# A change to a kernel

A Trainium2 kernel in raw Bass. Each change is traced through the code before it is run; then its result is given, and at the end why.

## The inputs

From the reference program:

~~~python
kernel_name = 'mk_gnn_preln_d2_gnn_r32_f0a046'
~~~

The reference program's inputs, by name, type and shape:

~~~text
x: float32 [3125, 128]
src: int32 [53125]
dst: int32 [53125]
L0_gnn_enc_w1: float32 [128, 128]
L0_gnn_enc_b1: float32 [128]
L0_gnn_enc_w2: float32 [128, 128]
L0_gnn_enc_b2: float32 [128]
L0_gnn_conv_w: float32 [5, 128, 128]
L0_gnn_gru_wih: float32 [384, 128]
L0_gnn_gru_whh: float32 [384, 128]
L0_gnn_gru_bih: float32 [384]
L0_gnn_gru_bhh: float32 [384]
L0_gnn_dec_w1: float32 [128, 128]
L0_gnn_dec_b1: float32 [128]
L0_gnn_dec_w2: float32 [128, 128]
L0_gnn_dec_b2: float32 [128]
L1_gnn_W1: float32 [256, 128]
L1_gnn_b1: float32 [256]
L1_gnn_W2: float32 [128, 256]
L1_gnn_b2: float32 [128]
~~~

## The kernel

This version passes the check below. Parts that the changes do not touch are left out, as marked.

~~~python
import concourse.bass as bass
from concourse import mybir
from contextlib import ExitStack
def gnn_kernel(nc, x, src, dst, enc_w1T, enc_b1, enc_w2T, enc_b2, conv_wT, gru_wihT, gru_whhT,
               gru_bih, gru_bhh, dec_w1T, dec_b1, dec_w2T, dec_b2, l1_w1T, l1_b1, l1_w2T, l1_b2, out):
    F32, F16, BF16, I32 = mybir.dt.float32, mybir.dt.float16, mybir.dt.bfloat16, mybir.dt.int32
    FP8 = mybir.dt.float8e3
    ALU, ACT, AX = mybir.AluOpType, mybir.ActivationFunctionType, mybir.AxisListType
    N, F = x.shape
    E = src.shape[0]
    L = conv_wT.shape[0]
    G = 3 * F
    HID = l1_w1T.shape[1]
    P = 125
    T = N // P
    assert T * P == N
    W = 4
    KW = 7
    PW = 112
    assert KW * PW * W >= N
    DP = (N + W - 1) // W * W
    NW = DP // W
    RL = 17
    NR = E // RL
    assert NR * RL == E
    SL = 128
    TR = (E - SL) // RL + 2
    NS = NR // P
    assert NS * P == NR
    J = 14
    GW = [5, 5, 4]
    NBT = KW * PW // J
    BL = 4
    BANKS = 3
    assert sum(GW) == J and PW % J == 0 and NBT % BL == 0 and BL * len(GW) % BANKS == 0
    TOP = 4096.0
    assert TOP > KW * PW * W
    LIMIT = 1000.0
    MAGIC = 12582912.0
    TC = 4
    CH = [(t, min(TC, T - t)) for t in range(0, T, TC)]
    NC = len(CH)
    NORMS = [(0, 4), (4, NC)]
# ... lines 44 to 46 left out
    table = nc.dram_tensor("edge_table", (TR, 2 * SL), I32, kind="Internal").ap()
    comb_dram = nc.dram_tensor("comb_scratch", (L, F, G), F32, kind="Internal").ap()
    ctx = ExitStack()
    with ctx:
        def sb(name, shape, dt):
            return ctx.enter_context(nc.sbuf_tensor(name, shape, dt))
        def sem(name):
            return ctx.enter_context(nc.semaphore(name))
        def carve(region, at, shape, dt):
            size = {F32: 4, I32: 4, F16: 2, BF16: 2}[dt]
            n = size
            for s in shape[1:]:
                n *= s
            v = region[0:shape[0], at:at + n].bitcast(dt)
            if len(shape) == 3:
                v = v.rearrange("p (a b) -> p a b", a=shape[1])
            if len(shape) == 4:
                v = v.rearrange("p (a b c) -> p a b c", a=shape[1], b=shape[2])
            return v
        AT = sb("AT", [128, T * DP], FP8)
        CT = sb("CT", [128, T * N + 3], FP8)
        HT = sb("HT", [128, N], F32)
        H16 = sb("H16", [128, 2, T, 2, F], F16)
        AT3 = AT[:, :].rearrange("p (t d) -> p t d", t=T)
# ... lines 71 to 97 left out
        PS = [ctx.enter_context(nc.psum_tensor(f"PS{i}", [128, 512], F32)) for i in range(8)]
        o = [0]
        def early(shape, dt):
            size = {F32: 4, I32: 4, F16: 2, BF16: 2}[dt]
            n = size
            for s in shape[1:]:
                n *= s
            v = carve(CT, o[0], shape, dt)
            o[0] += (n + 31) // 32 * 32
            return v
# ... lines 108 to 132 left out
        combS = early([128, L, G], F32)
        assert o[0] <= T * N, o[0]
        p2 = [0]
        def late(shape, dt):
            size = {F32: 4, I32: 4, F16: 2, BF16: 2}[dt]
            n = size
            for d in shape[1:]:
                n *= d
            v = carve(AT, p2[0], shape, dt)
            p2[0] += (n + 31) // 32 * 32
            return v
        w1 = late([128, HID], F32)
        w2 = late([128, HID // F, F], F32)
        l1b2 = late([128, F], F32)
        onesL = late([128, 128], F32)
        dinvB = late([128, N], F32)
        U32 = late([P, T, F], F32)
        OUT = late([P, T, F], F32)
        V16 = H16[:, 0, :, :, :]
        Z16 = late([P, T, 2 * F], F16).rearrange("p t (h f) -> p t h f", h=2)
        assert p2[0] <= T * DP
        gp = [0, 0]
        def spare(r, shape, dt):
            n = 2 if dt == F16 else 4
            for d in shape[1:]:
                n *= d
            v = carve((AT, CT)[r], gp[r], shape, dt)
            gp[r] += (n + 31) // 32 * 32
            return v
        gH, gA, gB, gD, gH1, gH2 = [spare(0, [128, N], F32) for _ in range(6)]
        gX, gU = [spare(1, [P, T, F], F32) for _ in range(2)]
        EC = E // T
        ebuf = spare(1, [1, 2, EC], I32)
        genc1, genc2 = [spare(1, [128, F], F32) for _ in range(2)]
        gcw = spare(1, [128, G], F32)
        gw1 = spare(1, [128, HID], F32)
        gw2 = spare(1, [128, HID // F, F], F32)
        gb2 = spare(1, [128, 1], F32)
        assert gp[0] <= T * DP and gp[1] <= T * N
        AGG, RB, ZB, NB, IB, TB, CB = (0, 1), 2, 3, 4, 5, 6, 7
        NBLK = T * T
        NCG = (NBLK + 3) // 4
        AHEAD = 4
        ENC = 4 * (NC + 1)
        COMB = [ENC + 2 * l for l in range(L)]
        PART = {4 * g + 10: (0, g) for g in range(NC - 1)}
        PART.update({ENC + n: cg for n, cg in enumerate(
            [(1, 0), (1, 1), (0, NC - 1)] + [(1, g) for g in range(2, NC)]
            + [(c, g) for c in range(2, AHEAD) for g in range(NC)])})
        assert max(PART) < NBT and len(PART) == AHEAD * NC
        EA, EC1, EC2, EB = 1, 6, 7, 0
        WBANK = (RB, ZB, NB)
        agg_bank = lambda q: PS[(IB, TB, CB)[q] if q < AHEAD - 1 else AGG[q % 2]]
        CPS = 8
        SPOT = [11, 14, 16, 19, 21, 24]
        CHOST = [q for q in range(AHEAD, L * NC) if 0 < q % NC < NC - 1]
        cgroups = lambda q: ([m for m in range(CPS * CHOST.index(q), CPS * CHOST.index(q) + CPS) if m < NCG]
                             if q in CHOST else [])
        table_loaded = sem("table_loaded"); samples_loaded = sem("samples_loaded")
        row_len_set = sem("row_len_set"); window_starts = sem("window_starts")
        compares_ready = sem("compares_ready"); samples_counted = sem("samples_counted")
        rows_found = sem("rows_found")
        rows_gathered = [sem(f"rows_gathered{k}") for k in range(KW)]
        keys_ready = sem("keys_ready"); keys_transposed = sem("keys_transposed")
        keys_copied = sem("keys_copied"); onehot_iotas = sem("onehot_iotas")
        onehots_ready = sem("onehots_ready"); windows_counted = sem("windows_counted")
        window_bank_free = sem("window_bank_free")
        ident_set = sem("ident_set"); ident16_set = sem("ident16_set"); gate_biases = sem("gate_biases")
        mhalf_set = sem("mhalf_set"); weights_loaded = sem("weights_loaded")
        weights2_loaded = sem("weights2_loaded"); x_loaded = sem("x_loaded"); x_reloaded = sem("x_reloaded")
        late_ones_set = sem("late_ones_set")
        variances_ready = sem("variances_ready"); roots_ready = sem("roots_ready")
        tile_normalized = sem("tile_normalized"); scales2_ready = sem("scales2_ready")
        x_transposed = sem("x_transposed"); x_copied = sem("x_copied"); enc1_product = sem("enc1_product")
        enc1_relu = sem("enc1_relu"); enc2_product = sem("enc2_product"); state_encoded = sem("state_encoded")
        encoded_transposed = sem("encoded_transposed"); encoded_copied = sem("encoded_copied")
        encoded_hi = sem("encoded_hi"); encoded_lo = sem("encoded_lo")
        comb_product = sem("comb_product"); comb_copied = sem("comb_copied"); comb_stored = sem("comb_stored")
        comb_loaded = [sem("comb_loaded0"), sem("comb_loaded1")]
        sum_ready = sem("sum_ready"); sum_copied = sem("sum_copied"); hidden_product = sem("hidden_product")
        reset_product = sem("reset_product"); update_product = sem("update_product")
        input_product = sem("input_product"); reset_gate = sem("reset_gate"); update_gate = sem("update_gate")
        new_gate = sem("new_gate"); reset_hidden = sem("reset_hidden"); new_input = sem("new_input")
        state_ready = sem("state_ready"); state_transposed = sem("state_transposed"); state_hi = sem("state_hi")
        state_lo = sem("state_lo")
        blocks_ready = sem("blocks_ready"); degree_summed = sem("degree_summed")
        blocks_copied = [sem("blocks_copied_vector"), sem("blocks_copied_scalar")]
# ... lines 220 to 251 left out
        def evac_block_group(eng, m):
            b0, nb = 4 * m, min(4, NBLK - 4 * m)
            eng.wait_ge(blocks_ready, m + 1)
            if 4 * m + nb > T * (T - 1):
                eng.wait_ge(degree_summed, T)
            if m < 2:
                eng.wait_ge(comb_stored, 16)
            o_, i_ = CT[0:P, b0 * P:(b0 + nb) * P], PS[CB][0:P, 0:nb * P]
            if m % 2 == 0:
                nc.vector.tensor_copy(o_, i_, saturate=False).then_inc(blocks_copied[0], 1)
            else:
                nc.scalar.activation(o_, i_, ACT.Copy, saturate=False).then_inc(blocks_copied[1], 1)
        def general_vector(dve):
            n = [0]
            def link(ins):
                n[0] += 1
                ins.then_inc(general_chain, 1)
                dve.wait_ge(general_chain, n[0])
            def norm(k):
                for t in range(T):
                    link(nc.vector.bn_stats(stat[0:P, 0, :], gX[:, t, :]))
                    link(nc.vector.bn_aggr(mv[0:P, t, :], stat[0:P, 0, :]))
                nc.vector.tensor_scalar(mv[0:P, :, 1], mv[0:P, :, 1], 1e-5, None, ALU.add).then_inc(gvariances_ready, 1)
                dve.wait_ge(groots_ready, k + 1)
                nc.vector.scalar_tensor_tensor(lnb[0:P, :], mv[0:P, :, 0], -1.0, lnsc[0:P, :], ALU.mult, ALU.mult
                                               ).then_inc(gnorm_ready, 1)
# ... lines 278 to 297 left out
            with dve.Fori(0, L) as l:
# ... lines 299 to 303 left out
                for c, (t0, nt) in enumerate(CH):
                    w = nt * P
                    H = gH[:, t0 * P:t0 * P + w]
# ... lines 307 to 309 left out
                    dve.wait_ge(gnew_input, l * (2 * NC) + (2 * c + 1))
                    nc.vector.tensor_tensor(rS[:, 0:w], PS[IB][:, 0:w], rS[:, 0:w], ALU.add).then_inc(gnew_input, 1)
                    dve.wait_ge(gnew_gate, l * (3 * NC) + (3 * c + 1))
                    nc.vector.tensor_tensor(H, H, nS[:, 0:w], ALU.subtract).then_inc(gnew_gate, 1)
# ... lines 314 to 317 left out
            dve.wait_ge(gstate_ready, L * NC)
            nc.vector.tensor_scalar(gH, gH, 0.0, None, ALU.max).then_inc(gstate_relu, 1)
            for c, (t0, nt) in enumerate(CH):
                y = yS[0:P, 0:nt * F].rearrange("p (t f) -> p t f", t=nt)
# ... lines 322 to 345 left out
            link(nc.vector.tensor_tensor(gA, gA, gD, ALU.mult))
            nc.vector.tensor_scalar(gA, gA, gb2[:, 0:1], None, ALU.add).then_inc(gsum2_ready, 1)
            for c, (t0, nt) in enumerate(CH):
                dve.wait_ge(gsum2_transposed, c + 1)
# ... lines 350 to 352 left out
        def general_tensor(pe):
            def to_features(k):
                for c, (t0, nt) in enumerate(CH):
                    pe.wait_ge(gtile_normalized, k * T + t0 + nt)
                    if k * NC + c >= 1:
                        pe.wait_ge(gnormal_copied, k * NC + c)
                    for j in range(nt):
                        last = nc.tensor.transpose(PS[TB][:, j * P:(j + 1) * P], gU[:, t0 + j, :], ident[0:P, 0:P])
                    last.then_inc(gnormal_transposed, 1)
# ... lines 362 to 370 left out
            with pe.Fori(0, L) as l:
                pe.wait_ge(glayer_weights, l * 16 + 16)
                pe.wait_ge(gsum_ready, l * 2 + 2)
                for c, (t0, nt) in enumerate(CH):
                    w = nt * P
                    H, A = gH[:, t0 * P:t0 * P + w], gA[:, t0 * P:t0 * P + w]
# ... lines 377 to 381 left out
                    nc.tensor.matmul(PS[NB][:, 0:w], whh[:, 2 * F:G], H, start=True, stop=True)
                    nc.tensor.matmul(PS[IB][:, 0:w], gcw[:, 2 * F:G], A, start=True, stop=True).then_inc(ggate_products, 1)
            pe.wait_ge(gstate_relu, 1)
            for c, (t0, nt) in enumerate(CH):
# ... lines 386 to 417 left out
        def general_scalar(act):
            def normalized(k):
                act.wait_ge(gnorm_ready, k + 1)
                if k:
                    act.wait_ge(gnormal_transposed, NC)
                for t in range(T):
                    nc.scalar.activation(gU[:, t, :], gX[:, t, :], ACT.Relu, bias=lnb[0:P, t:t + 1],
                                         scale=lnsc[0:P, t:t + 1]).then_inc(gtile_normalized, 1)
                for c, (t0, nt) in enumerate(CH):
                    act.wait_ge(gnormal_transposed, k * NC + c + 1)
                    nc.scalar.activation(gB[:, t0 * P:(t0 + nt) * P], PS[TB][:, 0:nt * P], ACT.Copy).then_inc(gnormal_copied, 1)
            normalized(0)
            for c, (t0, nt) in enumerate(CH):
# ... lines 431 to 461 left out
        def _(sp):
# ... lines 463 to 469 left out
            for d, v in ((enc1, enc_w1T), (enc2, enc_w2T), (convT, conv_wT.rearrange("l k m -> k l m")),
# ... lines 471 to 474 left out
                sp.dma_start(d, v).then_inc(weights_loaded, 16)
            sp.wait_ge(comb_copied, L)
            sp.dma_start(comb_dram.rearrange("l k m -> k l m"), combS).then_inc(comb_stored, 16)
            sp.wait_ge(comb_stored, 16)
            for l in range(L):
                if l >= 2:
                    sp.wait_ge(input_product, (l - 1) * NC)
                sp.dma_start(comb[:, l % 2, :], comb_dram[l, :, :]).then_inc(comb_loaded[l % 2], 16)
            sp.wait_ge(sum_ready, (L - 1) * NC)
            sp.dma_start(X32[0:P], x.rearrange("(t p) f -> p t f", p=P)).then_inc(x_reloaded, 16)
            sp.wait_ge(sum_ready, L * NC)
            sp.dma_start(w1, l1_w1T).then_inc(weights2_loaded, 16)
            sp.dma_start(w2, l1_w2T).then_inc(weights2_loaded, 16)
# ... lines 488 to 499 left out
                def edge_loads(first):
                    with sp.Fori(0, T) as k:
                        sp.wait_ge(gedges_used, first + k + 1)
                        sp.dma_start(ebuf[:, 0, :], src.rearrange("(k e) -> k e", e=EC)[bass.ds(k, 1), :]
                                     ).then_inc(gedges_loaded, 16)
                        sp.dma_start(ebuf[:, 1, :], dst.rearrange("(k e) -> k e", e=EC)[bass.ds(k, 1), :]
                                     ).then_inc(gedges_loaded, 16)
# ... lines 507 to 520 left out
        def _(pool):
# ... lines 522 to 552 left out
            for c, (t0, nt) in enumerate(CH):
# ... lines 554 to 557 left out
                pool.tensor_tensor(H16[0:P, 0, t0:t0 + nt, 1, :],
                                   yS[0:P, 0:nt * F].rearrange("p (t f) -> p t f", t=nt),
                                   H16[0:P, 0, t0:t0 + nt, 0, :], ALU.subtract).then_inc(encoded_lo, 1)
            pool.wait_ge(variances_ready, len(NORMS) + 1)
            pool.tensor_tensor(dinv[0:P, :], deg[0:P, :], mhalf[0:P, :], ALU.pow).then_inc(roots_ready, 1)
            def low_half(c):
                t0, nt = CH[c]
                pool.wait_ge(input2_hi, c + 1)
                pool.tensor_tensor(V16[0:P, t0:t0 + nt, 1, :], U32[:, t0:t0 + nt, :], V16[0:P, t0:t0 + nt, 0, :],
                                   ALU.subtract).then_inc(input2_lo, 1)
            for c, (t0, nt) in enumerate(CH):
                pool.wait_ge(variances_ready, len(NORMS) + 2 + c)
                pool.tensor_tensor(lnsc[0:P, t0:t0 + nt], mv[0:P, t0:t0 + nt, 1], mhalf[0:P, 0:nt], ALU.pow
                                   ).then_inc(roots_ready, 1)
                if c == NC - 5:
                    pool.wait_ge(sum_ready, L * NC)
                    pool.memset(onesL, 1.0).then_inc(late_ones_set, 1)
                    low_half(0)
# ... lines 576 to 586 left out
        def _(dve):
            n = [0]
            def link(ins):
                n[0] += 1
                ins.then_inc(vector_chain, 1)
                dve.wait_ge(vector_chain, n[0])
# ... lines 593 to 602 left out
            link(nc.vector.scalar_tensor_tensor(cnt, PS[1][0:PW, 0:KW], -1.0, cnt, ALU.add, ALU.add))
            nc.vector.tensor_scalar(idx, cnt, 0.0, float(TR - 1), ALU.max, ALU.min).then_inc(rows_found, 1)
            def norm_stats(t0, t1):
                for t in range(t0, t1):
                    last = nc.vector.bn_stats(stat[0:P, t - t0, :], X32[0:P, t, :])
                link(last)
                for t in range(t0, t1):
                    last = nc.vector.bn_aggr(mv[0:P, t, :], stat[0:P, t - t0, :])
                link(last)
            def first_norm(c0, c1):
                for t0, nt in CH[c0:c1]:
                    norm_stats(t0, t0 + nt)
                t0, t1 = CH[c0][0], CH[c1 - 1][0] + CH[c1 - 1][1]
                nc.vector.tensor_scalar(mv[0:P, t0:t1, 1], mv[0:P, t0:t1, 1], 1e-5, None, ALU.add).then_inc(variances_ready, 1)
            dve.wait_ge(x_loaded, 16)
            first_norm(*NORMS[0])
# ... lines 619 to 641 left out
            with dve.Fori(0, NBT // BL) as i:
                for k in range(BL):
                    dve.wait_ge(windows_counted, i * (BL * len(GW)) + (k + 1) * len(GW))
                    for oh, io, v, n_ in ((ohP, iotaP, pT, P), (ohK, iotaK, kT, W * T)):
                        last = nc.vector.tensor_tensor(
# ... lines 647 to 649 left out
            def decoder_bias(c):
                t0, nt = CH[c]
                dve.wait_ge(dec2_product, c + 1)
                y = yS[0:P, 0:nt * F].rearrange("p (t f) -> p t f", t=nt)
                nc.vector.tensor_tensor(y, PS[CB][0:P, 0:nt * F].rearrange("p (t f) -> p t f", t=nt),
                                        dec2b[0:P, :].unsqueeze(1).to_broadcast([P, nt, F]),
                                        ALU.add).then_inc(dec2_biased, 1)
            def decoded(c):
                t0, nt = CH[c]
                if c == 0:
                    dve.wait_ge(x_reloaded, 16)
                y = yS[0:P, 0:nt * F].rearrange("p (t f) -> p t f", t=nt)
                dve.wait_ge(sigmoid_ready, c + 1)
                link(nc.vector.tensor_tensor(X32[0:P, t0:t0 + nt, :], X32[0:P, t0:t0 + nt, :], y, ALU.add))
                norm_stats(t0, t0 + nt)
                nc.vector.tensor_scalar(mv[0:P, t0:t0 + nt, 1], mv[0:P, t0:t0 + nt, 1], 1e-5, None, ALU.add
                                        ).then_inc(variances_ready, 1)
            def norm_scales(c):
                t0, nt = CH[c]
                dve.wait_ge(roots_ready, len(NORMS) + 1 + c + 1)
                sc = lnsc[0:P, t0:t0 + nt]
                link(nc.vector.scalar_tensor_tensor(sc, dinv[0:P, t0:t0 + nt], S1, sc, ALU.mult, ALU.mult))
                nc.vector.scalar_tensor_tensor(lnb[0:P, t0:t0 + nt], mv[0:P, t0:t0 + nt, 0], -1.0, sc,
                                               ALU.mult, ALU.mult).then_inc(scales2_ready, 1)
            def degrees():
                dve.wait_ge(degree_summed, T)
                link(nc.vector.tensor_reduce(chk[0:P, 0:1], deg[0:P, :], AX.X, ALU.add))
                nc.vector.tensor_scalar(deg[0:P, :], deg[0:P, :], 1.0, 1.0, ALU.add, ALU.max).then_inc(variances_ready, 1)
                dve.wait_ge(roots_ready, len(NORMS) + 1)
                link(nc.vector.tensor_scalar(dinvs[0:P, :], dinv[0:P, :], S0, None, ALU.mult))
            def high_half(c):
                t0, nt = CH[c]
                dve.wait_ge(input2_ready, t0 + nt)
                nc.vector.tensor_copy(V16[0:P, t0:t0 + nt, 0, :], U32[:, t0:t0 + nt, :]).then_inc(input2_hi, 1)
            def decoded_tail():
# ... lines 685 to 694 left out
                for c in range(NC + 2):
                    if c < NC:
# ... lines 697 to 701 left out
                        nc.vector.scalar_tensor_tensor(aggS[:, 0:w], PS[AGG[(c + 1) % 2]][:, 0:w], 1.0 / S1,
                                                       dinvB[:, n0:n0 + w], ALU.mult, ALU.mult).then_inc(sum1_scaled, 1)
                    if c >= 2:
                        t0, nt = CH[c - 2]
# ... lines 706 to 711 left out
                link(nc.vector.tensor_reduce(chk[0:P, 2:3], Z16[:, :, 0, :], AX.XY, ALU.max, apply_absolute_value=True))
                nc.vector.tensor_scalar(chk[0:P, 2:3], chk[0:P, 2:3], LIMIT * S0, None, ALU.is_gt).then_inc(check_ready, 1)
                dve.wait_ge(check_summed, 1)
                nc.vector.tensor_scalar(flag_f[:, 0:1], PS[RB][0:1, 0:1], float(E), None, ALU.not_equal)
# ... lines 716 to 730 left out
            link(nc.vector.memset(chk[:, :], 0.0))
            dve.wait_ge(encoded_lo, NC)
            link(nc.vector.tensor_reduce(chk[:, 1:2], HT[:, :], AX.X, ALU.max, apply_absolute_value=True))
            link(nc.vector.tensor_scalar(chk[:, 1:2], chk[:, 1:2], LIMIT, None, ALU.is_gt))
            for l in range(L):
                for c in range(NC + 2):
# ... lines 737 to 741 left out
                    if 1 <= c <= NC:
                        n0, w = CH[c - 1][0] * P, CH[c - 1][1] * P
                        H = HT[:, n0:n0 + w]
# ... lines 745 to 751 left out
                        dve.wait_ge(input_product, q)
                        nc.vector.tensor_tensor(rS[:, 0:w], PS[IB][:, 0:w], rS[:, 0:w], ALU.add).then_inc(new_input, 1)
                    if c >= 2 and l < L - 1:
                        t0, nt = CH[c - 2]
                        dve.wait_ge(state_hi, q - 1)
                        nc.vector.scalar_tensor_tensor(
                            H16[0:P, (l + 1) % 2, t0:t0 + nt, 1, :],
                            PS[TB][0:P, 0:nt * F].rearrange("p (t f) -> p t f", t=nt), S0,
                            H16[0:P, (l + 1) % 2, t0:t0 + nt, 0, :], ALU.mult, ALU.subtract).then_inc(state_lo, 1)
                    if 1 <= c <= NC:
                        dve.wait_ge(new_gate, q)
# ... lines 763 to 785 left out
        def _(pe):
# ... lines 787 to 801 left out
            def windows(b):
                pe.wait_ge(onehots_ready, b + 1)
                j = 0
                for g, gw in enumerate(GW):
                    n = b * len(GW) + g
                    pe.wait_ge(window_bank_free, n + 1)
                    for w in range(gw):
                        last = nc.tensor.matmul(PS[WBANK[n % BANKS]][0:P, w * W * T:(w + 1) * W * T],
                                                ohP[:, b % BL, :, j], ohK[:, b % BL, :, j], start=True, stop=True)
                        j += 1
                    last.then_inc(windows_counted, 1)
            def combine(l):
                pe.wait_ge(encoded_copied, NC)
                if l >= 1:
                    pe.wait_ge(comb_copied, l)
                nc.tensor.matmul(PS[EB][:, 0:G], convT[:, l, :], wih, start=True, stop=True).then_inc(comb_product, 1)
            def encoder(s, part):
                if part == 0 and s < NC:
                    t0, nt = CH[s]
                    pe.wait_ge(tile_normalized, t0 + nt)
                    if s >= 1:
                        pe.wait_ge(x_copied, s)
                    for j in range(nt):
                        last = nc.tensor.transpose(PS[EA][:, j * P:(j + 1) * P], X32[0:P, t0 + j, :], ident[0:P, 0:P])
                    last.then_inc(x_transposed, 1)
                if part == 1 and s >= 1:
                    w = CH[s - 1][1] * P
                    pe.wait_ge(enc1_relu, s)
                    if s >= 2:
                        pe.wait_ge(state_encoded, s - 1)
                    nc.tensor.matmul(PS[EC2][:, 0:w], enc2, rS[:, 0:w], start=True, stop=True).then_inc(enc2_product, 1)
                if part == 2 and s < NC:
                    w = CH[s][1] * P
                    pe.wait_ge(x_copied, s + 1)
                    if s == 0:
                        pe.wait_ge(weights_loaded, 14 * 16)
                    else:
                        pe.wait_ge(enc1_relu, s)
                    nc.tensor.matmul(PS[EC1][:, 0:w], enc1, aggS[:, 0:w], start=True, stop=True).then_inc(enc1_product, 1)
                if part == 3 and s >= 1:
                    t0, nt = CH[s - 1]
                    pe.wait_ge(state_encoded, s)
                    if s >= 2:
                        pe.wait_ge(encoded_copied, s - 1)
                    for j in range(nt):
                        last = nc.tensor.transpose(PS[EB][0:P, j * F:(j + 1) * F],
                                                   HT[:, (t0 + j) * P:(t0 + j + 1) * P], ident[:, :])
                    last.then_inc(encoded_transposed, 1)
            def aggregate(bank, w, n0, adj, halves, c, groups=(), loops=False, ready=None, between=None):
                m = list(groups)
                for t in range(T):
                    if between is not None and t % TC == 0:
                        between(t // TC)
                    if ready is not None and t % TC == 0:
                        pe.wait_ge(*ready(t // TC))
                    for h in range(2):
                        last = nc.tensor.matmul(bank[:, 0:w], halves[0:P, t, h, :], adj[0:P, t, n0:n0 + w],
                                                start=(t == 0 and h == 0), stop=(t == T - 1 and h == 1 and not loops))
                    if m and t in SPOT:
                        block_group(m.pop(0))
                if loops:
                    t0, nt = CH[c]
                    for j in range(nt):
                        for h in range(2):
                            last = nc.tensor.matmul(bank[:, j * P:(j + 1) * P], halves[0:P, t0 + j, h, :],
                                                    ident16[0:P, 0:P], start=False, stop=(j == nt - 1 and h == 1))
                return last
            def block_group(m):
                if m == 0:
                    pe.wait_ge(sum_copied, AHEAD - 1)
                else:
                    pe.wait_ge(blocks_copied[(m - 1) % 2], (m - 1) // 2 + 1)
                b0, nb = 4 * m, min(4, NBLK - 4 * m)
                for j in range(nb):
                    tr, tc = divmod(b0 + j, T)
                    last = nc.tensor.matmul(PS[CB][0:P, j * P:(j + 1) * P], AT3[0:P, tc, tr * P:(tr + 1) * P],
                                            ident16[0:P, 0:P], start=True, stop=True)
                last.then_inc(blocks_ready, 1)
            def gates(l, q, c, groups=()):
                n0, w = CH[c][0] * P, CH[c][1] * P
                H = HT[:, n0:n0 + w]
                cl = comb[:, l % 2, :]
                pe.wait_ge(reset_gate, q) if q else pe.wait_ge(window_bank_free, NBT * len(GW) + 1)
                nc.tensor.matmul(PS[RB][:, 0:w], whh[:, 0:F], H, start=True, stop=False)
                for m in groups[0:1]:
                    block_group(m)
                pe.wait_ge(update_gate, q) if q else pe.wait_ge(window_bank_free, NBT * len(GW) + 2)
                nc.tensor.matmul(PS[ZB][:, 0:w], whh[:, F:2 * F], H, start=True, stop=False)
                pe.wait_ge(reset_hidden, q) if q else pe.wait_ge(window_bank_free, NBT * len(GW) + 3)
                nc.tensor.matmul(PS[NB][:, 0:w], whh[:, 2 * F:G], H, start=True, stop=True).then_inc(hidden_product, 1)
                for m in groups[1:2]:
                    block_group(m)
                pe.wait_ge(sum_copied, q + 1)
                if c == 0:
                    pe.wait_ge(comb_loaded[l % 2], 16 * (l // 2 + 1))
                nc.tensor.matmul(PS[RB][:, 0:w], cl[:, 0:F], aggS[:, 0:w], start=False, stop=True).then_inc(reset_product, 1)
                nc.tensor.matmul(PS[ZB][:, 0:w], cl[:, F:2 * F], aggS[:, 0:w], start=False, stop=True).then_inc(update_product, 1)
                for m in groups[2:]:
                    block_group(m)
                pe.wait_ge(new_input, q) if q else None
                nc.tensor.matmul(PS[IB][:, 0:w], cl[:, 2 * F:G], aggS[:, 0:w], start=True, stop=True).then_inc(input_product, 1)
            def decode1(c):
                n0, w = CH[c][0] * P, CH[c][1] * P
                pe.wait_ge(state_ready, (L - 1) * NC + c + 1)
                if c == 0:
                    pe.wait_ge(state_lo, (L - 1) * NC)
                else:
                    pe.wait_ge(dec1_relu, c)
                nc.tensor.matmul(PS[TB][:, 0:w], dec1[:, :], HT[:, n0:n0 + w], start=True, stop=True).then_inc(dec1_product, 1)
            def decode2(c):
                t0, nt = CH[c]
                pe.wait_ge(dec1_relu, c + 1)
                if c == 0:
                    pe.wait_ge(blocks_copied[0], (NCG + 1) // 2)
                    pe.wait_ge(blocks_copied[1], NCG // 2)
                else:
                    pe.wait_ge(dec2_biased, c)
                for j in range(nt):
                    last = nc.tensor.matmul(PS[CB][0:P, j * F:(j + 1) * F], HT[:, (t0 + j) * P:(t0 + j + 1) * P],
                                            dec2[:, :], start=True, stop=True)
                last.then_inc(dec2_product, 1)
            def state_back(l, c):
                t0, nt = CH[c]
                q = l * NC + c
                pe.wait_ge(state_ready, q + 1)
                if q >= 1:
                    pe.wait_ge(state_lo, q)
                for j in range(nt):
                    last = nc.tensor.transpose(PS[TB][0:P, j * F:(j + 1) * F],
                                               HT[:, (t0 + j) * P:(t0 + j + 1) * P], ident[:, :])
                last.then_inc(state_transposed, 1)
            def last_chunks(l):
                def step(g):
                    if g == 2:
                        gates(l, (l + 1) * NC - 1, NC - 1)
                    if g == NC - 3:
                        state_back(l, NC - 2)
                    if g == NC - 2:
                        state_back(l, NC - 1)
                return step
            def aggregate_part(q, g):
                pe.wait_ge(encoded_lo, g + 1)
                t0, nt = CH[g]
                n0, w = CH[q][0] * P, CH[q][1] * P
                for t in range(t0, t0 + nt):
                    for h in range(2):
                        last = nc.tensor.matmul(agg_bank(q)[:, 0:w], H16[0:P, 0, t, h, :], AT3[0:P, t, n0:n0 + w],
                                                start=(t == 0 and h == 0), stop=(t == T - 1 and h == 1))
                if g == NC - 1:
                    last.then_inc(sum_ready, 1)
            for b in range(NBT):
                windows(b)
                if b < ENC:
                    encoder(*divmod(b, 4))
                if b in COMB:
                    combine(COMB.index(b))
                if b in PART:
                    aggregate_part(*PART[b])
            pe.wait_ge(ident16_set, 1)
            for l in range(L):
                for c in range(NC):
                    q = l * NC + c
                    if AHEAD <= q:
                        n0, w = CH[c][0] * P, CH[c][1] * P
                        if q >= 2:
                            pe.wait_ge(sum_copied, q - 1)
                        ready = between = None
                        if c == 0 and l >= 1:
                            ready = lambda g: (state_lo, (l - 1) * NC + g + 1)
                            between = last_chunks(l - 1)
                        aggregate(agg_bank(q), w, n0, AT3, H16[:, l % 2], c, cgroups(q)[0:len(SPOT)], ready=ready,
                                  between=between).then_inc(sum_ready, 1)
                    if 1 <= c <= NC:
                        gates(l, q - 1, c - 1, cgroups(q)[len(SPOT):])
                    if 2 <= c and l < L - 1:
                        state_back(l, c - 2)
                    if l == L - 1:
                        if 2 <= c:
                            decode1(c - 2)
                        if 3 <= c:
                            decode2(c - 3)
            def last_decodes(g):
                if g == 1:
                    gates(L - 1, L * NC - 1, NC - 1)
                if g == 2:
                    decode1(NC - 2)
                    decode2(NC - 3)
                if g == 3:
                    decode1(NC - 1)
                    decode2(NC - 2)
                if g == 4:
                    decode2(NC - 1)
                if g >= 2:
                    for c in range(2 * g - 4, min(2 * g - 2, NC)):
                        column_scales(c)
            def column_scales(c):
                t0, nt = CH[c]
                if c == 0:
                    pe.wait_ge(roots_ready, len(NORMS) + 1)
                    pe.wait_ge(update_gate, L * NC)
                if c >= 2:
                    pe.wait_ge(scales_copied, c - 1)
                for j in range(nt):
                    last = nc.tensor.matmul(PS[RB + c % 2][:, j * P:(j + 1) * P],
                                            dinv[0:P, t0 + j:t0 + j + 1].to_broadcast([P, 128]),
                                            ident[0:P, 0:P], start=True, stop=True)
                last.then_inc(scales_product, 1)
            def expand(c):
                w = CH[c][1] * P
                pe.wait_ge(sum1_scaled, c + 1)
                if c == 0:
                    pe.wait_ge(weights2_loaded, 48)
                    pe.wait_ge(scales_copied, NC)
                else:
                    pe.wait_ge(expand_relu, 2 * c)
                for k in range(HID // F):
                    nc.tensor.matmul(PS[RB + k][:, 0:w], w1[:, k * F:(k + 1) * F], aggS[:, 0:w],
                                     start=True, stop=True).then_inc(expand_product, 1)
            def project(c):
                nt = CH[c][1]
                pe.wait_ge(expand_relu, 2 * (c + 1))
                if c >= 1:
                    pe.wait_ge(projected_lo, c)
                for j in range(nt):
                    for k in range(HID // F):
                        last = nc.tensor.matmul(PS[IB][0:P, j * F:(j + 1) * F],
                                                (rS, zS)[k][:, j * P:(j + 1) * P], w2[:, k, :],
                                                start=(k == 0), stop=(k == 1))
                last.then_inc(project_product, 1)
            def last_projections(g):
                if g == 1:
                    expand(NC - 1)
                if g == 2:
                    project(NC - 2)
                if g == 4:
                    project(NC - 1)
            pe.wait_ge(sum_copied, L * NC - 1)
            for c in range(NC):
                n0, w = CH[c][0] * P, CH[c][1] * P
                if c >= 2:
                    pe.wait_ge(sum1_scaled, c - 1)
                if c == 1:
                    pe.wait_ge(sum_copied, L * NC)
                aggregate(PS[AGG[(c + 1) % 2]], w, n0, CT3, V16, c, loops=True,
                          ready=(lambda g: (input2_lo, g + 1)) if c == 0 else None,
                          between=last_decodes if c == 0 else None).then_inc(sum1_ready, 1)
                if c >= 1:
                    expand(c - 1)
                if c >= 2:
                    project(c - 2)
            for c in range(NC + 1):
# ... lines 1053 to 1057 left out
                if c < NC:
# ... lines 1059 to 1063 left out
                    aggregate(PS[AGG[c % 2]], w, n0, CT3, Z16, c, loops=True,
                              ready=(lambda g: (projected_lo, g + 1)) if c == 0 else None,
                              between=last_projections if c == 0 else None).then_inc(sum2_ready, 1)
                if c >= 1:
                    nt = CH[c - 1][1]
# ... lines 1069 to 1079 left out
        def _(act):
            def decode_sig(c):
                nt = CH[c][1]
                act.wait_ge(dec2_biased, c + 1)
                nc.scalar.activation(yS[0:P, 0:nt * F], yS[0:P, 0:nt * F], ACT.Sigmoid).then_inc(sigmoid_ready, 1)
            ndeg = [0]
            def degree(t):
                if ndeg[0] == 0:
                    act.wait_ge(comb_stored, 16)
                    act.wait_ge(window_bank_free, BANKS + NBT * len(GW))
                else:
                    act.wait_ge(degree_summed, ndeg[0])
                ndeg[0] += 1
                nc.scalar.activation(CT3[0:P, T - 1, :], AT3[0:P, t, 0:N], ACT.Copy, saturate=False,
                                     accum_out=deg[0:P, t:t + 1]).then_inc(degree_summed, 1)
            def column_scales(c):
                t0, nt = CH[c]
                act.wait_ge(scales_product, c + 1)
                if c == 0:
                    act.wait_ge(sum_ready, L * NC)
                nc.scalar.activation(dinvB[:, t0 * P:(t0 + nt) * P], PS[RB + c % 2][:, 0:nt * P], ACT.Copy
                                     ).then_inc(scales_copied, 1)
            def second_input(c):
                t0, nt = CH[c]
                if c == 0:
                    act.wait_ge(sum_ready, L * NC)
                act.wait_ge(scales2_ready, c + 1)
                for t in range(t0, t0 + nt):
                    nc.scalar.activation(U32[:, t, :], X32[0:P, t, :], ACT.Relu, bias=lnb[0:P, t:t + 1],
                                         scale=lnsc[0:P, t:t + 1]).then_inc(input2_ready, 1)
            def windows(b):
                for g in range(len(GW)):
                    n = b * len(GW) + g
                    w0 = b * J + sum(GW[:g])
                    gw = min(GW[g], NW - w0)
                    act.wait_ge(windows_counted, BL * len(GW) + n + 1)
                    nc.scalar.activation(
                        AT3[0:P, :, w0 * W:(w0 + gw) * W].rearrange("p t (w d) -> p w t d", w=gw),
                        PS[WBANK[n % BANKS]][0:P, 0:gw * W * T].rearrange("p (w t d) -> p w t d", w=gw, t=T),
                        ACT.Copy, saturate=False).then_inc(window_bank_free, 1)
            def encoder(s, part):
                if part == 0 and s < NC:
                    w = CH[s][1] * P
                    act.wait_ge(x_transposed, s + 1)
                    if s >= 1:
                        act.wait_ge(enc1_product, s)
                    nc.scalar.activation(aggS[:, 0:w], PS[EA][:, 0:w], ACT.Relu).then_inc(x_copied, 1)
                if part == 1 and s >= 1:
                    n0, w = CH[s - 1][0] * P, CH[s - 1][1] * P
                    act.wait_ge(enc2_product, s)
                    nc.scalar.activation(HT[:, n0:n0 + w], PS[EC2][:, 0:w], ACT.Identity, bias=bias[:, B_E2:B_E2 + 1]
                                         ).then_inc(state_encoded, 1)
                if part == 2 and s < NC:
                    w = CH[s][1] * P
                    act.wait_ge(enc1_product, s + 1)
                    if s == 0:
                        act.wait_ge(weights_loaded, 14 * 16)
                    else:
                        act.wait_ge(enc2_product, s)
                    nc.scalar.activation(rS[:, 0:w], PS[EC1][:, 0:w], ACT.Relu, bias=bias[:, B_E1:B_E1 + 1]
                                         ).then_inc(enc1_relu, 1)
                if part == 3 and s >= 1:
                    t0, nt = CH[s - 1]
                    act.wait_ge(encoded_transposed, s)
                    if s >= 2:
                        act.wait_ge(encoded_lo, s - 1)
                    nc.scalar.activation(yS[0:P, 0:nt * F], PS[EB][0:P, 0:nt * F], ACT.Copy, scale=S0).then_inc(encoded_copied, 1)
            act.wait_ge(keys_copied, 1)
            act.sem_inc(window_bank_free, BANKS)
            def aggregated(q):
                w = CH[q % NC][1] * P
                act.wait_ge(sum_ready, q + 1)
                if q >= 1:
                    act.wait_ge(input_product, q)
                nc.scalar.activation(aggS[:, 0:w], agg_bank(q)[:, 0:w], ACT.Copy, scale=1.0 / S0).then_inc(sum_copied, 1)
            for b in range(NBT):
                windows(b)
                if b < ENC:
                    encoder(*divmod(b, 4))
                if b in COMB:
                    act.wait_ge(comb_product, COMB.index(b) + 1)
                    nc.scalar.activation(combS[:, COMB.index(b), :], PS[EB][:, 0:G], ACT.Copy).then_inc(comb_copied, 1)
                if b == ENC + 4:
                    aggregated(0)
            act.wait_ge(gate_biases, 1)
            for l in range(L):
                for c in range(NC + 2):
                    q = l * NC + c
                    if c < NC:
                        for m in cgroups(q):
                            if m % 2 == 1:
                                evac_block_group(act, m)
                        if 0 <= q - 3 < T:
                            degree(q - 3)
                        if q >= 1:
                            aggregated(q)
                    if 1 <= c <= NC:
                        w = CH[c - 1][1] * P
                        act.wait_ge(reset_product, q)
                        if q >= 2:
                            act.wait_ge(new_gate, q - 1)
                        nc.scalar.activation(rS[:, 0:w], PS[RB][:, 0:w], ACT.Sigmoid, bias=bias[:, B_R:B_R + 1]
                                             ).then_inc(reset_gate, 1)
                        act.wait_ge(update_product, q)
                        if q >= 2:
                            act.wait_ge(state_ready, q - 1)
                        nc.scalar.activation(zS[:, 0:w], PS[ZB][:, 0:w], ACT.Sigmoid, bias=bias[:, B_Z:B_Z + 1]
                                             ).then_inc(update_gate, 1)
                    if l == L - 1 and NC - 1 <= c <= NC:
                        second_input(2 * (c - NC + 1))
                    if c >= 2 and l < L - 1:
                        t0, nt = CH[c - 2]
                        act.wait_ge(state_transposed, q - 1)
                        nc.scalar.activation(H16[0:P, (l + 1) % 2, t0:t0 + nt, 0, :],
                                             PS[TB][0:P, 0:nt * F].rearrange("p (t f) -> p t f", t=nt),
                                             ACT.Copy, scale=S0).then_inc(state_hi, 1)
                    if 1 <= c <= NC:
                        act.wait_ge(new_input, q)
                        nc.scalar.activation(nS[:, 0:w], rS[:, 0:w], ACT.Tanh, bias=bias[:, B_IN:B_IN + 1]
                                             ).then_inc(new_gate, 1)
                    if l == L - 1 and c == NC - 1:
                        second_input(1)
                    if l == L - 1 and c >= 2:
                        n0, w = CH[c - 2][0] * P, CH[c - 2][1] * P
                        act.wait_ge(dec1_product, c - 1)
                        nc.scalar.activation(HT[:, n0:n0 + w], PS[TB][:, 0:w], ACT.Relu, bias=bias[:, B_D1:B_D1 + 1]
                                             ).then_inc(dec1_relu, 1)
                    if l == L - 1 and c >= 3:
                        decode_sig(c - 3)
                    if l == L - 1 and c >= NC:
                        second_input(3 + c - NC)
                        for k in range(2 * (c - NC), 2 * (c - NC) + 2):
# ... lines 1212 to 1218 left out
            for c in range(1, NC + 2):
                if c <= NC:
                    w = CH[c - 1][1] * P
                    for k in range(HID // F):
# ... lines 1223 to 1225 left out
                        nc.scalar.activation((rS, zS)[k][:, 0:w], PS[RB + k][:, 0:w], ACT.Relu,
                                             bias=bias[:, B_L1 + k:B_L1 + k + 1]).then_inc(expand_relu, 1)
                if c >= 1 and c <= NC:
                    t0, nt = CH[c - 1]
                    act.wait_ge(project_product, c)
                    for j in range(nt):
                        last = nc.scalar.activation(Z16[:, t0 + j, 0, :], PS[IB][0:P, j * F:j * F + F], ACT.Copy,
                                                    scale=dinvs[0:P, t0 + j:t0 + j + 1])
                    last.then_inc(projected_hi, 1)
            for c in range(NC):
                w = CH[c][1] * P
                act.wait_ge(sum2_ready, c + 1)
                if c >= 1:
                    act.wait_ge(sum2_transposed, c)
                nc.scalar.activation(aggS[:, 0:w], PS[AGG[c % 2]][:, 0:w], ACT.Copy, scale=1.0 / S0
                                     ).then_inc(sum2_copied, 1)
            act.wait_ge(flag_ready, 1)
            with act.If(act.value_load(flag[0:1, 0:1], min_val=0, max_val=1000) > 0):
                general_scalar(act)
_IN = ['x', 'src', 'dst', 'enc_w1T', 'enc_b1', 'enc_w2T', 'enc_b2', 'conv_wT', 'gru_wihT', 'gru_whhT',
       'gru_bih', 'gru_bhh', 'dec_w1T', 'dec_b1', 'dec_w2T', 'dec_b2', 'l1_w1T', 'l1_b1', 'l1_w2T', 'l1_b2']
def layout(inputs):
# ... lines 1248 to 1252 left out
    H = g('gru_whh').shape[1]
# ... lines 1254 to 1265 left out
def kernel(**inputs):
    import numpy as np
    import concourse.bacc as bacc
    from concourse.bass_utils import run_bass_kernel_spmd
    nc = bacc.Bacc("TRN2", target_bir_lowering=False, num_devices=1)
    arrays = layout(inputs)
    args = [nc.dram_tensor(f"in_{n}", arrays[n].shape, mybir.dt.from_np(arrays[n].dtype),
                           kind="ExternalInput").ap() for n in _IN]
    out = nc.dram_tensor("out", inputs['x'].shape, mybir.dt.float32, kind="ExternalOutput").ap()
    gnn_kernel(nc, *args, out)
    r = run_bass_kernel_spmd(nc, [{f"in_{n}": arrays[n] for n in _IN}], core_ids=[0])
    return np.asarray(r.results[0]["out"])
~~~

## The check

Each version is built for the chip and then run in the instruction-level simulator with its race detector on. The run must end, and the outputs must be finite and agree with the reference within bounds. A version can fail by a data race, a semaphore race, a deadlock, NaN or inf, wrong values, a read of memory that it has not written, or a refusal by the build. The simulator fills memory that was never written with NaN and refuses most reads of bytes that still belong to an earlier tile.

## Change 1, to the kernel above

~~~diff
--- before.py
+++ after.py
@@ -172,20 +172,14 @@
         AGG, RB, ZB, NB, IB, TB, CB = (0, 1), 2, 3, 4, 5, 6, 7
         NBLK = T * T
         NCG = (NBLK + 3) // 4
-        AHEAD = 4
         ENC = 4 * (NC + 1)
         COMB = [ENC + 2 * l for l in range(L)]
-        PART = {4 * g + 10: (0, g) for g in range(NC - 1)}
-        PART.update({ENC + n: cg for n, cg in enumerate(
-            [(1, 0), (1, 1), (0, NC - 1)] + [(1, g) for g in range(2, NC)]
-            + [(c, g) for c in range(2, AHEAD) for g in range(NC)])})
-        assert max(PART) < NBT and len(PART) == AHEAD * NC
         EA, EC1, EC2, EB = 1, 6, 7, 0
         WBANK = (RB, ZB, NB)
-        agg_bank = lambda q: PS[(IB, TB, CB)[q] if q < AHEAD - 1 else AGG[q % 2]]
+        agg_bank = lambda q: PS[AGG[q % 2]]
         CPS = 8
         SPOT = [11, 14, 16, 19, 21, 24]
-        CHOST = [q for q in range(AHEAD, L * NC) if 0 < q % NC < NC - 1]
+        CHOST = [q for q in range(L * NC) if 0 < q % NC < NC - 1]
         cgroups = lambda q: ([m for m in range(CPS * CHOST.index(q), CPS * CHOST.index(q) + CPS) if m < NCG]
                              if q in CHOST else [])
         table_loaded = sem("table_loaded"); samples_loaded = sem("samples_loaded")
@@ -867,9 +861,7 @@
                                                     ident16[0:P, 0:P], start=False, stop=(j == nt - 1 and h == 1))
                 return last
             def block_group(m):
-                if m == 0:
-                    pe.wait_ge(sum_copied, AHEAD - 1)
-                else:
+                if m >= 1:
                     pe.wait_ge(blocks_copied[(m - 1) % 2], (m - 1) // 2 + 1)
                 b0, nb = 4 * m, min(4, NBLK - 4 * m)
                 for j in range(nb):
@@ -939,38 +931,29 @@
                     if g == NC - 2:
                         state_back(l, NC - 1)
                 return step
-            def aggregate_part(q, g):
-                pe.wait_ge(encoded_lo, g + 1)
-                t0, nt = CH[g]
-                n0, w = CH[q][0] * P, CH[q][1] * P
-                for t in range(t0, t0 + nt):
-                    for h in range(2):
-                        last = nc.tensor.matmul(agg_bank(q)[:, 0:w], H16[0:P, 0, t, h, :], AT3[0:P, t, n0:n0 + w],
-                                                start=(t == 0 and h == 0), stop=(t == T - 1 and h == 1))
-                if g == NC - 1:
-                    last.then_inc(sum_ready, 1)
             for b in range(NBT):
                 windows(b)
                 if b < ENC:
                     encoder(*divmod(b, 4))
                 if b in COMB:
                     combine(COMB.index(b))
-                if b in PART:
-                    aggregate_part(*PART[b])
             pe.wait_ge(ident16_set, 1)
+            pe.wait_ge(window_bank_free, BANKS + NBT * len(GW))
+            pe.wait_ge(comb_copied, L)
             for l in range(L):
                 for c in range(NC):
                     q = l * NC + c
-                    if AHEAD <= q:
-                        n0, w = CH[c][0] * P, CH[c][1] * P
-                        if q >= 2:
-                            pe.wait_ge(sum_copied, q - 1)
-                        ready = between = None
-                        if c == 0 and l >= 1:
-                            ready = lambda g: (state_lo, (l - 1) * NC + g + 1)
-                            between = last_chunks(l - 1)
-                        aggregate(agg_bank(q), w, n0, AT3, H16[:, l % 2], c, cgroups(q)[0:len(SPOT)], ready=ready,
-                                  between=between).then_inc(sum_ready, 1)
+                    n0, w = CH[c][0] * P, CH[c][1] * P
+                    if q >= 2:
+                        pe.wait_ge(sum_copied, q - 1)
+                    ready = between = None
+                    if q == 0:
+                        ready = lambda g: (encoded_lo, g + 1)
+                    elif c == 0:
+                        ready = lambda g: (state_lo, (l - 1) * NC + g + 1)
+                        between = last_chunks(l - 1)
+                    aggregate(agg_bank(q), w, n0, AT3, H16[:, l % 2], c, cgroups(q)[0:len(SPOT)], ready=ready,
+                              between=between).then_inc(sum_ready, 1)
                     if 1 <= c <= NC:
                         gates(l, q - 1, c - 1, cgroups(q)[len(SPOT):])
                     if 2 <= c and l < L - 1:
@@ -1159,8 +1142,6 @@
                 if b in COMB:
                     act.wait_ge(comb_product, COMB.index(b) + 1)
                     nc.scalar.activation(combS[:, COMB.index(b), :], PS[EB][:, 0:G], ACT.Copy).then_inc(comb_copied, 1)
-                if b == ENC + 4:
-                    aggregated(0)
             act.wait_ge(gate_biases, 1)
             for l in range(L):
                 for c in range(NC + 2):
@@ -1171,8 +1152,7 @@
                                 evac_block_group(act, m)
                         if 0 <= q - 3 < T:
                             degree(q - 3)
-                        if q >= 1:
-                            aggregated(q)
+                        aggregated(q)
                     if 1 <= c <= NC:
                         w = CH[c - 1][1] * P
                         act.wait_ge(reset_product, q)
~~~

### Trace

1. Hunks in order.
- Hunk 1 drops `AHEAD` and `PART`. `agg_bank` becomes `PS[AGG[q % 2]]`, that is banks 0 and 1. `CHOST` now ranges from q = 0 instead of q = 4, so `cgroups` moves every block group m to an earlier q.
- Hunk 2: `block_group(0)` loses its wait on `sum_copied`.
- Hunk 3 removes `aggregate_part`. PE gains waits on `window_bank_free` (BANKS + NBT*len(GW)) and on `comb_copied` (L). Every q now goes through `aggregate`, with q = 0 gated by `encoded_lo`.
- Hunk 4 drops ACT's `aggregated(0)` at b == ENC + 4.
- Hunk 5: ACT calls `aggregated(q)` for every q in the layer loop.

2. Sizes. `KW * PW * W` = 7*112*4 = 3136 >= N = 125*T, so T <= 25. The last `windows` trip (b = 55) has w0 up to 55*14 + 10 = 780, and `gw = min(GW[g], NW - w0)` must be positive, so NW >= 781 and N >= 3121. Hence T = 25, N = 3125, NW = 782. CH has six chunks of 4 and one of 1, so NC = 7. NBT = 56, ENC = 32, NBLK = 625, NCG = 157. The old CHOST had to hold 157 groups at 8 each, so 20 hosts. L = 4 gives 2 + 15 = 17 and L = 5 gives 22, so L >= 5.

3. Bank 0 for q = 0: is `EB` still being read? Its users are the encoder transposes and `combine`, and ACT evacuates the latter into `combS` with `comb_copied`. The new `pe.wait_ge(comb_copied, L)` closes this. ACT's last comb copy is at b = 32 + 2(L-1), inside its windows loop, and it does not depend on the layer loop, so this wait can be met.

4. Bank 1 for q = 1: `EA` was read by ACT with `x_copied`. Encoder part 2 on PE waits `x_copied, s + 1` up to 7. The bank is free.

5. The new wait on `window_bank_free` needs 3 + 168 = 171. ACT gives `sem_inc(window_bank_free, BANKS)` and then 56*3 increments, total 171. ACT reaches them without anything from the PE layer loop. The wait is satisfiable and orders all of AT before the aggregation.

6. Banks 5, 6 and 7 after losing the ahead sums. IB is first written in this phase by `gates` at q = 0 with no wait; the printed lines show no reader of bank 5 before it. TB = 6 was `EC1`, and PE waited `enc1_relu, s` to 7. CB = 7 was `EC2`, read by ACT under `state_encoded`; part 3 waits `state_encoded, s` to 7. So `block_group(0)` without its wait finds bank 7 read out, and it has no sum in that bank to protect any more.

7. Rotation of banks 0 and 1. At q = 2, `pe.wait_ge(sum_copied, q - 1)` asks for 1, the copy of sum 0 out of bank 0. At q = 3 it asks for 2, bank 1. A middle trip q = 20 asks for 19, which is the copy of sum 18. Each holds.

8. ACT `aggregated(0)` writes `aggS`, last read by `enc1` matmuls. ACT waited `enc1_product, s + 1` up to 7, so those reads are finished. `sum_copied` reaches 1 before `gates` at q = 0 asks for `sum_copied, q + 1`. That path agrees in count.

9. Blocks written to CT earlier, now from q = 1: can group 0 overwrite `combS` or one-hots? `evac_block_group` waits `comb_stored, 16` for m < 2, and `blocks_ready` comes from a PE matmul after all window matmuls; the PSUM and TensorE pages of the Trainium skill say matmuls complete in program order. Later groups follow through the `blocks_copied` chain in `block_group`. Other early buffers are declared in omitted lines and stay unjudged.

10. The other CT user is `degree`, which writes `CT3[0:P, T - 1, :]` as scratch, the bytes of blocks 600 to 624. The guard is `if 4 * m + nb > T * (T - 1): eng.wait_ge(degree_summed, T)`. For m = 149, 596 + 4 = 600 is not above 600. For m = 150, 604 > 600, so it waits for `degree_summed` >= 25. Which q hosts m = 150, and has ACT done 25 degrees by then?

11. ACT runs `if 0 <= q - 3 < T: degree(q - 3)`, after the evacuations of the same q. So degree 0 comes at q = 3, degree 24 at q = 27, one increment each.

12. Old hosts: 4, 5 (indices 0, 1), 8..12 (2..6), 15..19 (7..11), 22..26 (12..16), 29, 30, 31 (17, 18, 19). Group 150 has index 150 // 8 = 18, so q = 30, after q = 27. The guard could be met there.

13. New hosts: 1..5 (0..4), 8..12 (5..9), 15..19 (10..14), 22..26 (15..19). Index 18 is q = 25, holding m = 144..151. Index 19 is q = 26.

14. ACT at q = 25: it has run degrees 0..21, so `degree_summed` = 22. It enters `for m in cgroups(q): if m % 2 == 1: evac_block_group(act, m)` with 145, 147, 149, 151. For 151 it waits `blocks_ready, 152` and then `degree_summed, 25`. The lines that would raise the count from 22 to 25 are `degree(22)`, `degree(23)`, `degree(24)`, later on this same ACT queue at q = 25, 26, 27. ACT cannot pass.

15. Could another engine supply those increments? `degree_summed` is incremented only in the ACT function `degree`; the printed vector and tensor lines only wait on it. Group 150 is even and goes to the vector engine, which waits for 25 also. PE's `block_group(151)` waits `blocks_copied[0]` >= 76, the copy of 150, so `blocks_ready` stays at 151. ACT therefore already stops at `blocks_ready, 152`, with the cycle vector -> ACT degree -> PE -> vector. Both routes close on ACT, whatever the timing.

16. Weighing. The bank hand-overs and semaphore counts of the serialised sums hold on the printed lines. The moved host list puts groups 150 and 151 at q = 25, ahead of the 25th degree sum at q = 27. This is certain on every schedule. The remaining risk of an earlier fault lies in early CT buffers declared in left-out lines, for which no printed line gives evidence. The forecast is a deadlock in the fourth layer.

Verdict before the run: it deadlocks (chance of passing: 3 in 100).

### Result

The version deadlocked.

~~~text
DeadlockException: Deadlock detected!
simulate(): machine quiescent with 38 timeline(s) still parked — deadlock:
  core 0 I-1068: parked on SemWait { wait: SyncWait { sync_type: semaphore, id: 165, ant_name: Some("degree_summed"), wait_mode: sem_ge_imm, wait_value: Some(25), wait_reg: None }, receive_overhead_ns: 7 }
  core 0 I-320: parked on SemWait { wait: SyncWait { sync_type: semaphore, id: 130, ant_name: Some("variances_ready"), wait_mode: sem_ge_imm, wait_value: Some(3), wait_reg: None }, receive_overhead_ns: 35 }
[cut]
~~~

## Trying a fix

Step 15 found it: I-1068 in the cut message is parked on `degree_summed` for 25, the guard of group 150 or 151; the engine is not printed. `CHOST` from 0 set it off. Both groups must follow q = 27; starting hosts at 4 restores that and keeps all sums serial.

~~~diff
--- before.py
+++ after.py
@@ -180,5 +180,5 @@
         CPS = 8
         SPOT = [11, 14, 16, 19, 21, 24]
-        CHOST = [q for q in range(L * NC) if 0 < q % NC < NC - 1]
+        CHOST = [q for q in range(4, L * NC) if 0 < q % NC < NC - 1]
         cgroups = lambda q: ([m for m in range(CPS * CHOST.index(q), CPS * CHOST.index(q) + CPS) if m < NCG]
                              if q in CHOST else [])
~~~

Hosts become 4, 5, 8 to 12, 15 to 19, 22 to 26, then 29 onward. Index 18 is q = 30, so groups 150 and 151 come after the degree of q = 27. With L at least 5 there are 22 hosts for 157 groups, and index 19 at q = 31 takes the last five. The remaining risk is a hazard in the serialised first sums that the deadlock hid; their printed bank and count waits hold. Chance of passing: 88 in 100.

The patched version passed the check.

The run confirms that the start of the host list was the fault; the patched version was not run on a chip. The patch cures it and gives up block copies at q = 1 to 3. A start of 3, untried, puts index 18 at q = 29, also late enough. "group 150 or 151": group 151 stops earlier, at `blocks_ready` 152. The vector engine's `degrees()` waits for the same count of 25, and its call and vector's call for group 150 are in left-out lines. The parked wait is most likely that of group 150: ACT reaches `degree(24)` at q = 27 only after `new_input` 26, so in a version that passes `degrees()` must come after that increment on vector.

## Why change 1 failed

The deciding rule comes from the code: each queue is in order, and on ACT the missing increments stand behind a wait that needs them. The Trainium skill's page on debugging hangs lists unsatisfiable semaphore waits as a hang cause, so a chip would hang too (not run). Before the change, `AHEAD` = 4 as the start of the host list protected these lines.

The trace in hindsight. The forecast was right, by the real cause. Steps 10 to 15 decided it. Step 15 matters most, since it shows that ACT stops first at another wait, so the parked one is likely vector's. Its remark that printed tensor lines wait on `degree_summed` is false: no printed PE line names that semaphore, and the cycle does not need it. Steps 3 and 6 trust the printed users of banks 0 and 5, and step 9 leaves the early CT buffers in omitted lines open. The patched version's pass supports the bank hand-overs and the dropped `sum_copied` wait in the simulator, with hosts from q = 4; no passing run tested the start of block copies at q = 1.

To carry over. When a change alters the list that assigns work to loop trips, recompute the trip of each guarded item, the earliest first, and compare it with the trip at which the increments that its guard needs are issued. The order matters where those increments stand on the same in-order queue behind the guard, or on another queue behind a wait that needs the guarded work, directly or through other engines.
